# A change to a kernel

A Trainium2 kernel in raw Bass. Each change is traced through the code before it is run; then its result is given, and at the end why.

## The inputs

The reference program's inputs, by name, type and shape:

~~~text
x: float32 [8, 128, 128]
ctx_768: float32 [8, 128, 96]
mask_BxS_bf1: bool [8, 128]
mask_BxS2_bf1: bool [8, 128]
mask_BxS2_bk0: bool [8, 128]
L0_attn_Wq: float32 [128, 1024]
L0_attn_Wk: float32 [128, 1024]
L0_attn_Wv: float32 [128, 1024]
L0_attn_Wo: float32 [1024, 128]
L0_xattn_Wq: float32 [128, 512]
L0_xattn_Wk: float32 [96, 512]
L0_xattn_Wv: float32 [96, 512]
L0_xattn_Wout: float32 [512, 128]
L0_xattn_bout: float32 [128]
L0_ffn_router_w: float32 [8, 128]
L0_ffn_w1: float32 [8, 128, 512]
L0_ffn_b1: float32 [8, 512]
L0_ffn_w2: float32 [8, 512, 128]
L0_ffn_b2: float32 [8, 128]
L1_attn_Wq: float32 [16, 128, 64]
L1_attn_Wk: float32 [16, 128, 64]
L1_attn_Wv: float32 [16, 128, 64]
L1_attn_proj_w: float32 [128, 1024]
L1_attn_proj_b: float32 [128]
L1_xattn_Wq: float32 [128, 128]
L1_xattn_Wk: float32 [96, 128]
L1_xattn_Wv: float32 [96, 128]
L1_xattn_W_film_in: float32 [128, 256]
L1_xattn_b_film_in: float32 [256]
L1_xattn_W_film_out: float32 [128, 256]
L1_xattn_b_film_out: float32 [256]
L1_xattn_g_norm_in: float32 [128]
L1_xattn_b_norm_in: float32 [128]
L1_xattn_g_norm_out: float32 [128]
L1_xattn_b_norm_out: float32 [128]
L1_xattn_g_ffn: float32 [128]
L1_xattn_b_ffn: float32 [128]
L1_xattn_W1: float32 [128, 512]
L1_xattn_b1: float32 [512]
L1_xattn_W2: float32 [512, 128]
L1_xattn_b2: float32 [128]
L1_xattn_log_dt: float32 [128]
L1_xattn_A_re: float32 [128, 64]
L1_xattn_A_im: float32 [128, 64]
L1_xattn_C_re: float32 [128, 64]
L1_xattn_C_im: float32 [128, 64]
L1_xattn_D_skip: float32 [128]
L1_xattn_mod_gate: float32 []
L1_ffn_wqkv: float32 [2, 128, 1536]
L1_ffn_q_scale: float32 [2, 64]
L1_ffn_k_scale: float32 [2, 64]
L1_ffn_wo: float32 [2, 512, 128]
L1_ffn_ln_g: float32 [2, 128]
L1_ffn_ln_b: float32 [2, 128]
L1_ffn_w1: float32 [2, 128, 682]
L1_ffn_b1: float32 [2, 682]
L1_ffn_w2: float32 [2, 341, 128]
L1_ffn_b2: float32 [2, 128]
L2_attn_Wq: float32 [128, 128]
L2_attn_bq: float32 [128]
L2_attn_Wk: float32 [128, 128]
L2_attn_bk: float32 [128]
L2_attn_Wv: float32 [128, 128]
L2_attn_bv: float32 [128]
L2_attn_Wo: float32 [128, 128]
L2_attn_bo: float32 [128]
L2_attn_rel_k_emb: float32 [257, 8]
L2_attn_rel_v_emb: float32 [257, 8]
L2_xattn_Wq: float32 [128, 128]
L2_xattn_Wk: float32 [96, 128]
L2_xattn_Wv: float32 [96, 128]
L2_xattn_Wo: float32 [128, 128]
L2_ffn_gate_w: float32 [128, 8]
L2_ffn_w1: float32 [8, 128, 512]
L2_ffn_w2: float32 [8, 512, 128]
L3_attn_Wq_down: float32 [128, 1024]
L3_attn_Wk_down: float32 [128, 1024]
L3_attn_Wv_down: float32 [128, 1024]
L3_attn_Wq_up_c: float32 [64, 4]
L3_attn_Wq_up_e: float32 [64, 4]
L3_attn_Wk_up_c: float32 [64, 4]
L3_attn_Wk_up_e: float32 [64, 4]
L3_attn_Wv_up: float32 [64, 8]
L3_attn_Wc: float32 [128, 128]
L3_xattn_ln_x_g: float32 [96]
L3_xattn_ln_x_b: float32 [96]
L3_xattn_ln_l_g: float32 [128]
L3_xattn_ln_l_b: float32 [128]
L3_xattn_qn_g: float32 [64]
L3_xattn_kn_g: float32 [64]
L3_xattn_Wq: float32 [128, 128]
L3_xattn_Wkv: float32 [256, 96]
L3_xattn_Wlkv: float32 [256, 128]
L3_xattn_Wo: float32 [128, 128]
L3_xattn_bo: float32 [128]
L3_ffn_w_g: float32 [128, 8]
L3_ffn_c_fc: float32 [8, 128, 512]
L3_ffn_c_proj: float32 [8, 512, 128]
~~~

## The kernel

This version passes the check below. Parts that the changes do not touch are left out, as marked.

~~~python
import itertools
from contextlib import ExitStack
import numpy as np
import concourse.bass as bass
from concourse import mybir
LAYERS = (0, 1, 2, 3, 4, 5, 6, 7, 8, 9, 10, 11)
ALU = mybir.AluOpType
ACT = mybir.ActivationFunctionType
F32 = mybir.dt.float32
BF16 = mybir.dt.bfloat16
AX_X = mybir.AxisListType.X
ds = bass.ds
P = 128
B = 8
PAIRS = B // 2
D = 128
CTX = 96
BANK = 512
BIG = 3.0e38
FAR = 2.0 ** 100
class Marks:
    def __init__(self, sem, names, base=0):
        self.sem, self.names, self.now, self.base = sem, list(names), 0, base
# ... lines 24 to 42 left out
    def at(self, name, it=0):
        place = self.names.index(name)
        if isinstance(it, int) and it == self.last_turn:
            place -= sum(n in self.left_out for n in self.names[:place])
        return (it + 1) * len(self.names) + (self.base + place + 1)
class Core:
# ... lines 49 to 58 left out
    def count(self, name):
        if name not in self.counts:
            self.counts[name] = Count(self.sem(name))
        self.counts[name].base = self.counts[name].raised
        return self.counts[name]
    def loop_marks(self, name, names, loops):
        count = self.count(name)
        count.raised += (loops + 1) * len(names)
        return Marks(count.sem, names, count.base)
# ... lines 68 to 82 left out
        self.tensor, self.at = tensor, 0
    def take(self, *shape):
        n = int(np.prod(shape))
        ap = self.tensor[:, self.at:self.at + n]
        self.at += n
        assert self.at <= self.tensor.shape[1], self.at
        if len(shape) == 2:
            ap = ap.rearrange("p (a b) -> p a b", a=shape[0])
        if len(shape) == 3:
            ap = ap.rearrange("p (a b c) -> p a b c", a=shape[0], b=shape[1])
        return ap
def for_heads(bias, n=4):
    return bias.unsqueeze(1).broadcast_to([bias.shape[0], n, bias.shape[1]])
def layer_l0_xattn(core, tag, w):
    nc, ps, norm = core.nc, core.ps, NormInBlock(core)
    H, K = 8, 64
    CH = H * K // P
    S_BANKS, T_BANKS, F_BANKS, O_BANKS = (0, 1), (2, 3), (4, 5), (6, 7)
    c = Carve(core.scratch)
    wq, wk, wv = w.take(H * K), w.take(H * K), w.take(H * K)
    wo, bo = w.take(CH, D), w.take(D)
    kT, qT = c.take(CH, B * P), c.take(2 * CH, 2 * P).rearrange("p (r i) t -> p r i t", r=2)
# ... lines 105 to 111 stand in the diff
    (ones_set, x_out, biased, filled, emptied, scores, tops, shifted, turned, exped, valued, inverse, normed, added) = (
        core.count(n) for n in (
            "ones_set", "x_out", "x_biased", "bank_filled", "bank_emptied", "attn_scores", "attn_tops", "attn_shifted",
            "attn_turned", "attn_exped", "attn_valued", "attn_inverse", "attn_normed", "attn_added"))
    TURNS = range(-1, B + 2)
    first = [("k", 0, i) for i in range(CH)] + [("v", 0), ("q", 0, 0), ("q", 0, 1)]
# ... lines 118 to 128 stand in the diff
            nc.gpsimd.memset(vaug[:, :, :, K:K + 1], 1.0).then_inc(ones_set.sem, ones_set.up())
            for h in range(2):
                norm.pool(pool, h)
            pool.wait_ge(*core.w_loaded[tag])
            for h in range(2):
                pool.wait_ge(norm.xn.sem, norm.batch(norm.xn, B // 2 * (h + 1) - 1))
# ... lines 135 to 153 stand in the diff
                if kind == "k":
                    t = nc.tensor.matmul(out[:, :], wk[0:CTX, m * P:(m + 1) * P], core.ctxT[0:CTX, half(n)],
                                         start=True, stop=True)
                elif kind == "v":
# ... lines 158 to 163 left out
                t.then_inc(filled.sem, filled.up())
# ... lines 165 to 172 left out
            for n in TURNS:
                if 0 <= n < B:
                    for par in range(2):
# ... lines 176 to 178 left out
                        for i in range(CH):
                            t = nc.tensor.transpose(ps[T_BANKS[par]][:, i * P:(i + 1) * P],
                                                    shift[:, par, i * P:(i + 1) * P], core.ident[:, :])
# ... lines 182 to 188 stand in the diff
                                                 qT[rows(par), b // 2 % 2, i, b % 2 * P:(b % 2 + 1) * P],
                                                 kT[rows(par), i, b * P:(b + 1) * P], start=True, stop=True)
# ... lines 191 to 197 stand in the diff
                    t.then_inc(filled.sem, filled.up())
                for fill in ahead(n):
                    if fill == ("q", 2, 0):
# ... lines 201 to 207 stand in the diff
                    for par in range(2):
# ... lines 209 to 211 left out
                        for i in range(CH):
                            t = nc.tensor.matmul(ps[O_BANKS[par]][:, i * (K + 1):(i + 1) * (K + 1)], prob[:, CH * par + i, :],
                                                 vaug[:, n, 2 * i + par, :], start=True, stop=True)
                        t.then_inc(valued.sem, valued.up())
                if 0 <= n - 1 < B:
                    pe.wait_ge(normed.sem, normed.at(2 * (n - 1) + 1))
                    out = bank()
                    for i in range(CH):
                        t = nc.tensor.transpose(out[:, i * P:(i + 1) * P], o[:, (n - 1) % 2, i * P:(i + 1) * P],
                                                core.ident[:, :])
# ... lines 222 to 234 stand in the diff
                    a = nc.scalar.copy(vaug[:, n, :, 0:K], src[:, :].rearrange("p (h k) -> p h k", k=K))
                else:
                    a = nc.scalar.mul(qT[:, n % 2, 2 * m:2 * m + 2, :], src[:, :].rearrange("p (i t) -> p i t", i=2), K ** -0.5)
                a.then_inc(emptied.sem, emptied.up())
            core.load_table(ACT.Exp)
            for fill in first:
# ... lines 241 to 243 left out
                empty(*fill)
            for n in TURNS:
                if 0 <= n < B:
                    for par in range(2):
# ... lines 248 to 269 stand in the diff
                        nc.vector.tensor_reduce(top[:, par, :], by_head(ps[S_BANKS[par]][:, :]), AX_X, ALU.max, negate=True) \
                            .then_inc(tops.sem, tops.up())
                    for par in range(2):
                        dve.wait_ge(tops.sem, tops.at(2 * (n + 1) + par))
# ... lines 274 to 280 stand in the diff
                        nc.vector.reciprocal(inv[:, par, :], out[:, :, K]).then_inc(inverse.sem, inverse.up())
                    if n >= 2:
                        dve.wait_ge(filled.sem, filled.at(place["o", n - 2]))
                    for par in range(2):
                        dve.wait_ge(inverse.sem, inverse.at(2 * n + par))
                        out = ps[O_BANKS[par]][:, 0:CH * (K + 1)].rearrange("p (h k) -> p h k", k=K + 1)
                        nc.vector.tensor_tensor(o[:, n % 2, :].rearrange("p (i r k) -> p i r k", i=CH, r=2)[:, :, par, :],
                                                out[:, :, 0:K], inv[:, par, :].unsqueeze(2).broadcast_to([P, CH, K]),
# ... lines 289 to 291 left out
        self.sem, self.raised, self.base = sem, 0, 0
    def up(self, by=1):
        self.raised += by
        return by
    def at(self, n, by=1):
        return self.base + (n + 1) * by
class NormInBlock:
    EVENTS = ("stats", "aggr", "eps", "rstd", "xn", "turned")
    def __init__(self, core, src=None, out=None, earlier=None):
        self.core, self.nc = core, core.nc
        self.src, self.out = core.x if src is None else src, core.xn if out is None else out
# ... lines 303 to 305 left out
        self.stats, self.aggr, self.eps, self.rstd, self.xn, self.turned = counts
# ... lines 307 to 310 left out
    def dve_stats(self, dve, h):
        nc, core, half = self.nc, self.core, B // 2
        st, mv, ve = core.ln_st, core.ln_mv, core.ln_ve
        for b in range(half * h, half * h + half):
            nc.vector.bn_stats(st[:, b, :], self.src[:, b, :]).then_inc(self.stats.sem, self.stats.up())
        for b in range(half * h, half * h + half):
            dve.wait_ge(self.stats.sem, self.batch(self.stats, b))
            nc.vector.bn_aggr(mv[:, b, :], st[:, b, :]).then_inc(self.aggr.sem, self.aggr.up())
        dve.wait_ge(self.aggr.sem, self.batch(self.aggr, half * h + half - 1))
        nc.vector.tensor_scalar(ve[:, half * h:half * h + half], mv[:, half * h:half * h + half, 1], 1e-5, None,
                                ALU.add).then_inc(self.eps.sem, self.eps.up())
    def dve_xn(self, dve, h):
        core, half = self.core, B // 2
        dve.wait_ge(self.rstd.sem, self.half(self.rstd, h))
# ... lines 325 to 333 left out
    def pool(self, pool, h):
        core, half = self.core, B // 2
        pool.wait_ge(self.eps.sem, self.half(self.eps, h))
        rows = slice(half * h, half * h + half)
        self.nc.gpsimd.tensor_tensor(core.ln_rstd[:, rows], core.ln_ve[:, rows], core.ln_half[:, rows], ALU.pow) \
            .then_inc(self.rstd.sem, self.rstd.up())
# ... lines 340 to 345 left out
class SmallHeads:
# ... lines 347 to 349 left out
    def __init__(self, core, c, wo, more=None, o=None):
        self.core, self.nc, self.wo = core, core.nc, wo
# ... lines 352 to 359 left out
        self.oT, self.inv, self.o2 = m.take(BANK), m.take(2, 16), m.take(2, P)
# ... lines 361 to 369 left out
    def by_head(self, ap):
        return ap.rearrange("p (h k) -> p h k", h=4)
# ... lines 372 to 498 left out
    nc, ps, norm = core.nc, core.ps, NormInBlock(core)
# ... lines 500 to 504 left out
        core.count(n) for n in ("ones_set", "keys_made", "values_made", "keys_out", "keys_read",
                                                "keys_out1", "values_out", "x_out", "queries_made", "queries_out"))
# ... lines 507 to 578 left out
    nc, ps, norm = core.nc, core.ps, NormInBlock(core)
# ... lines 580 to 588 left out
        core.count(n) for n in ("ones_set", "eff_made", "eff_out", "x_out", "made", "rotated",
                                                "k_summed", "q_summed", "keys_out", "values_made", "values_out"))
# ... lines 591 to 697 left out
        self.core, self.nc, self.tag = core, core.nc, tag
# ... lines 699 to 701 left out
        self.picks, self.before = [c.take(B, 8) for _ in range(2)], [c.take(B, 8) for _ in range(2)]
# ... lines 703 to 705 left out
        at = 64 * n
# ... lines 707 to 739 left out
class RouteWithCapacity(Route):
    CAP = int(2 * 1.25 * B * P // 8)
# ... lines 742 to 751 left out
        nc, val, prob, before = self.nc, self.val, self.prob, self.before
# ... lines 753 to 780 left out
def mixture(core, tag, c, w1, w2, act_func, route, aside=None):
    nc, ps, x, norm = core.nc, core.ps, core.x, NormInBlock(core)
    other = None if aside is None else NormInBlock(core, aside, aside, earlier=norm)
    E, HC = 8, 4
# ... lines 785 to 789 left out
    x_out, up_made, up_out, down_made, added = (core.count(n) for n in (
# ... lines 791 to 811 left out
            def up(u):
                e, h = u // 2, u % 2
                if h == 0:
                    pe.wait_ge(loads[e % 2].sem, loads[e % 2].at(e // 2, 32))
                for i in range(HC):
                    if u > 0:
                        pe.wait_ge(up_out.sem, up_out.at((u - 1) * HC + i))
                    nc.tensor.matmul(ps[UP_BANKS[i]][:, :], wa[e % 2][:, i * P:(i + 1) * P], core.xnT[:, half(h)],
                                     start=True, stop=True).then_inc(up_made.sem, up_made.up())
# ... lines 821 to 884 left out
def dve_softmax(core, dve, link, prob, col, logits_done, shifted, exp_done, done):
# ... lines 886 to 889 left out
    nc.vector.tensor_tensor(prob, logits, over_experts(col), ALU.subtract).then_inc(shifted.sem, shifted.up())
# ... lines 891 to 913 left out
def layer_l0_ffn(core, tag, w, w1, w2):
    nc, ps, norm = core.nc, core.ps, NormInBlock(core)
    E, HC = 8, 4
    CAP = int(P * 2.0 / E) + 1
    N = B * CAP
    PARTS = ((0, 3), (3, 6), (6, 8))
    c = Carve(core.scratch)
    wr, b1, b2, tri, order = w.take(E), w.take(E, HC), w.take(E), w.take(P), w.take(CAP)
# ... lines 922 to 924 left out
    taken, yT = c.take(E, B, CAP), c.take(B, E, CAP)
    hT = [c.take(HC, N) for _ in range(2)]
    y = c.take(B, D)
    prob, col, mask, place = c.take(B, E), c.take(B), c.take(B, E), c.take(B, E)
# ... lines 929 to 933 left out
     weighed, gathered, copied, up, gelu, down, down_out, filled, emptied, spread, added) = (
        core.count(n) for n in (
            "route_chain", "route_logits", "route_shifted", "route_exp", "route_by_token", "route_by_expert",
            "route_chosen", "route_gates", "route_picks", "route_counts", "x_out", "rows_loaded", "attn_tops",
            "attn_shifted", "attn_scores", "qk_out", "attn_projected", "attn_exped", "attn_valued", "attn_outs",
            "bank_filled", "bank_emptied", "attn_turned", "attn_added"))
    turns = [("given", k, h) for k in range(3) for h in range(2)] + [("out", k, h) for k in range(3) for h in range(2)]
    at = {1: {0: turns[0], 1: turns[1]}, 2: {0: turns[2], 1: turns[3]}, 3: {0: turns[4], 1: turns[5]},
          5: {0: turns[6], 1: turns[7]}, 7: {0: turns[8], 1: turns[9]}, 9: {0: turns[10], 1: turns[11]}}
    spread_at = {6: 0, 8: 1, 10: 2}
    with nc.Block(tag, no_gpsimd_drain=True) as block:
# ... lines 945 to 952 left out
        @block.gpsimd
# ... lines 954 to 960 stand in the diff
                norm.pe(pe, h, OUT_BANKS[h])
# ... lines 962 to 980 left out
            fills = itertools.count()
            def turn(task):
                kind, k, h = task
                f = next(fills)
                if f > 0:
                    pe.wait_ge(emptied.sem, emptied.at(f - 1))
                first, last = PARTS[k]
                if kind == "given":
                    pe.wait_ge(weighed.sem, weighed.at(2 * h + 1))
                else:
                    pe.wait_ge(down_out.sem, down_out.at(last - 1))
                for i in range(4):
                    src = (scored if kind == "given" else yT)[:, 4 * h + i, first:last, :].rearrange("p e c -> p (e c)")
                    t = nc.tensor.transpose(ps[TURN_BANK][0:CAP * (last - first), i * P:(i + 1) * P], src,
                                            core.ident[:, :])
                t.then_inc(filled.sem, filled.up())
            for e in range(E + 3):
# ... lines 998 to 1005 left out
                if e in spread_at:
                    k = spread_at[e]
                    rows = slice(0, CAP * (PARTS[k][1] - PARTS[k][0]))
                    pe.wait_ge(emptied.sem, emptied.at(7 + 2 * k))
# ... lines 1010 to 1027 left out
        def _(act):
# ... lines 1029 to 1038 left out
            for e in range(E):
                if e >= 2:
                    act.wait_ge(down.sem, down.at(e - 2))
                for i in range(HC):
                    m = HC * e + i
                    act.wait_ge(up.sem, up.at(m))
                    nc.scalar.activation(hT[e % 2][:, i, :], ps[UP_BANKS[m % 3]][:, 0:N], ACT.Gelu,
                                         bias=b1[:, e, i:i + 1]).then_inc(gelu.sem, gelu.up())
        @block.vector
        def _(dve):
# ... lines 1049 to 1056 left out
            for r in range(CAP // 8 + 1):
                src = left if r else own
# ... lines 1059 to 1077 left out
            fills = itertools.count()
            def empty(task):
                kind, k, h = task
                f = next(fills)
                dve.wait_ge(filled.sem, filled.at(f))
                if kind == "out" and k > 0:
                    dve.wait_ge(spread.sem, spread.at(2 * (k - 1) + 1))
                rows = slice(0, CAP * (PARTS[k][1] - PARTS[k][0]))
                dst = given[k] if kind == "given" else y[rows]
                nc.vector.tensor_copy(flat(dst[:, 4 * h:4 * h + 4, :]), ps[TURN_BANK][rows, :]) \
                    .then_inc(emptied.sem, emptied.up())
# ... lines 1089 to 1098 left out
            for h in range(2):
                dve.wait_ge(spread.sem, spread.at(4 + h))
                xs = flat(core.x[:, 4 * h:4 * h + 4, :])
                nc.vector.tensor_tensor(xs, xs, ps[OUT_BANKS[h]][:, :], ALU.add).then_inc(added.sem, added.up())
def layer_l0_attn(core, tag, w):
    nc, ps, norm = core.nc, core.ps, NormInBlock(core)
    CH, K = 8, 64
# ... lines 1106 to 1110 left out
    K_BANKS, T_BANKS, U_BANKS, G_BANKS = (0, 1), (2, 3), (4, 5), (6, 7)
# ... lines 1112 to 1115 left out
     sums_act, heads_made, inverse, scaled, joined, joined_out, projected, added) = (
        core.count(n) for n in (
            "x_out", "keys_out1", "keys_out", "keys_made", "attn_tops", "attn_exped", "attn_turned", "qk_out",
            "exped_left", "queries_made", "queries_out", "attn_shifted", "attn_scores", "attn_inverse", "attn_normed",
            "attn_valued", "attn_outs", "attn_projected", "attn_added"))
# ... lines 1121 to 1265 left out
def layer_l1_attn(core, tag, w):
    nc, ps, norm = core.nc, core.ps, NormInBlock(core)
    H, K, UNITS, STEPS = 16, 64, B // 2, 2 * B
    S_BANKS, T_BANKS, F_BANKS, O_BANKS = (0, 1), (2, 3), (4, 5), (6, 7)
# ... lines 1270 to 1277 left out
    o, oT = c.take(2 * 4, P).rearrange("p (r j) d -> p r j d", r=2), c.take(H, P)
    yT, y = c.take(2, P), c.take(2, D)
    by_head = lambda ap: ap.rearrange("p (h k) -> p h k", k=P)
# ... lines 1281 to 1284 left out
     normed, added) = (
        core.count(n) for n in (
            "ones_set", "x_out", "bank_filled", "bank_emptied", "v_stored", "v_loaded0", "v_loaded1",
            "attn_scores", "attn_tops", "attn_shifted", "attn_turned", "attn_exped", "attn_valued", "attn_inverse",
            "attn_normed", "attn_added"))
# ... lines 1290 to 1296 left out
    order = []
# ... lines 1298 to 1301 left out
    place = {name: f for f, name in enumerate(order)}
# ... lines 1303 to 1331 left out
            def bank():
                f = next(fills)
                if f >= 2:
                    pe.wait_ge(emptied.sem, emptied.at(f - 2))
                return ps[F_BANKS[f % 2]]
# ... lines 1337 to 1420 left out
            def bank():
                f = next(fills)
                act.wait_ge(filled.sem, filled.at(f))
                return ps[F_BANKS[f % 2]]
            def empty(u, m):
                src = bank()
                if m < 4:
                    b = 2 * u + m // 2
                    if b >= 2 and m % 2 == 0:
                        act.wait_ge(stored.sem, stored.at(b - 2, 16))
                    a = nc.scalar.copy(vtok[:, b % 2, m % 2 * BANK:m % 2 * BANK + BANK], src[:, :])
                else:
                    dst, first, scale = (qT, 4 * (m - 4), K ** -0.5) if m < 8 else (kT, 4 * (m - 8), 1.0)
                    a = nc.scalar.mul(
                        dst[:, u % 2, :, :].rearrange("p s (t i) -> p s t i", i=H)[:, :, :, first:first + 4],
                        src[:, :].rearrange("p (i s t) -> p s t i", i=4, t=8), scale)
                a.then_inc(emptied.sem, emptied.up())
# ... lines 1438 to 1495 left out
        super().__init__(core, out=out)
        self.first, self.chained = core.count("norm_first"), core.count("chained")
    def pool(self, pool, h):
        core, tt, rows = self.core, self.nc.gpsimd.tensor_tensor, slice(B // 2 * h, B // 2 * (h + 1))
        var, ve, rstd, power = core.ln_mv[:, rows, 1], core.ln_ve[:, rows], core.ln_rstd[:, rows], core.ln_half[:, rows]
# ... lines 1501 to 1509 left out
def layer_l3_xattn(core, tag, w):
    nc, ps = core.nc, core.ps
    H, K, STEPS = 2, 64, B // 2
# ... lines 1513 to 1524 left out
    top, inv, o, oT = c.take(2, 2), c.take(4), c.take(2, P), c.take(2, P)
# ... lines 1526 to 1531 left out
    by_head = lambda ap: ap.rearrange("p (n k) -> p n k", k=K)
# ... lines 1533 to 1536 left out
     inverse, divided, turned_out, outT, projected, added) = (
        core.count(n) for n in (
            "ones_set", "qk_turned", "keys_out1", "keys_made", "values_made", "values_out", "squared", "reduced",
            "summed", "rooted", "united", "turned_half", "keys_out", "x_out", "x_biased", "qk_made", "made_squared",
            "made_reduced", "made_clamped", "made_rooted", "added_half", "keys_read", "queries_out", "queries_made",
            "qk_out", "attn_scores", "attn_tops", "attn_shifted", "attn_turned", "attn_exped", "attn_valued",
            "attn_inverse", "attn_normed", "attn_turned_out", "attn_outT", "attn_projected", "attn_added"))
# ... lines 1544 to 1779 left out
def layer_l2_attn(core, tag, w):
    nc, ps, norm = core.nc, core.ps, NormInBlock(core)
# ... lines 1782 to 1787 left out
    part, part_inv = w.take(2 * 16, 8).rearrange("p (u h) d -> p u h d", u=2), w.take(2, 16)
# ... lines 1789 to 1796 left out
        core.count(n) for n in ("ones_set", "x_out", "queries_made", "keys_made", "values_made", "masked_out",
                                "queries_out", "keys_read", "keys_out", "values_out", "rel_made", "rel_out_act",
                                "rel_out_dve", "x_biased", "relv_made", "relv_act", "relv_dve", "relv_back",
                                "relv_inverse", "relv_normed", "relv_summed"))
    half = lambda h: slice(h * BANK, h * BANK + BANK)
    with nc.Block(tag, no_gpsimd_drain=True) as block:
# ... lines 1803 to 1909 left out
        def _(act):
# ... lines 1911 to 1915 left out
            for i in range(4):
                nc.scalar.activation(qm[:, i, half(0)], ps[4][:, :], ACT.Identity, scale=of_four[:, i:i + 1],
                                     bias=bq[:, i:i + 1]).then_inc(masked_out.sem, masked_out.up())
# ... lines 1919 to 1997 left out
def layer_l1_ffn(core, tag, w):
    nc, ps = core.nc, core.ps
    DEPTH, HID, H, K, HF = 2, 341, 8, 64, D // 2
    WIDTHS = [P, P, HID - 2 * P]
    CHUNKS = len(WIDTHS)
    A_BANKS, T_BANKS, QK_BANKS, O_BANKS = (0, 1), (2, 3), (4, 5), (6, 7)
    Y_AT = 4 * (K + 1)
    NEXT_BANK, LAST_BANK, HANDS = A_BANKS[1], QK_BANKS[0], B + 1
# ... lines 2006 to 2008 left out
    res, xn2, xn2T, moved = c.take(B, D), c.take(2, D), c.take(B * P), c.take(2, HF)
    sq, unit_, turned, cosed, rotated = (c.take(2, BANK) for _ in range(5))
    qkT, shift, prob = c.take(2, 4, P), c.take(2, BANK), c.take(2, 4, P)
    vaug = c.take(3 * H, K + 1).rearrange("p (r h) d -> p r h d", r=3)
    squares, ss, rn, power = c.take(2 * H), c.take(2 * H), c.take(2 * H), c.take(2 * H)
# ... lines 2014 to 2020 stand in the diff
    for d in range(DEPTH):
        wqkv[d], wo[d], w1[d], w2[d] = w.take(3 * BANK), w.take(4, D), w.take(2 * HID), w.take(3, D)
        ba[d], bg[d], b2[d], lg[d], lb[d] = w.take(3), w.take(3), w.take(D), w.take(1), w.take(1)
        gains[d] = [w.take(K) for _ in range(4)]
    norm = NormInBlock(core, out=res)
    by_dim = lambda ap: ap.rearrange("p (h k) -> p h k", k=K)
    by_head = lambda ap: ap.rearrange("p (h k) -> p h k", k=P)
    half = lambda h: slice(h * BANK, h * BANK + BANK)
# ... lines 2029 to 2033 left out
     gelu_made, gated, down_made, biased, joined) = (
        core.count(n) for n in (
            "ones_set", "x_biased", "x_turned", "keys_out1", "x_out", "qk_made", "squared", "values_made", "values_out",
            "reduced", "summed", "rooted", "united", "turned_half", "added_half", "qk_turned", "qk_out", "attn_scores",
            "attn_tops", "attn_shifted", "attn_turned", "attn_exped", "attn_valued", "attn_inverse", "attn_normed",
            "attn_turned_out", "attn_outT", "attn_projected", "attn_added", "made_turned", "keys_out", "shift_dve",
            "made_reduced", "made_clamped", "made_rooted", "made_normed", "gated_up", "gated_gelu", "gated_gate",
            "gated_down", "shift_act", "gated_add"))
    chunk_at = lambda d, h, i: (2 * d + h) * CHUNKS + i
    hand_at = lambda d, n: d * HANDS + n
    with nc.Block(tag, no_gpsimd_drain=True) as block:
        @block.gpsimd
        def _(pool):
# ... lines 2047 to 2058 left out
            def rotate(d, g):
                for n in range(2):
# ... lines 2061 to 2064 left out
                                            sin.broadcast_to([P, H, 2, 32]), ALU.mult)
                    nc.gpsimd.tensor_tensor(by_dim(cosed[:, n, :]), by_dim(unit_[:, n, :]),
# ... lines 2067 to 2074 stand in the diff
                nc.gpsimd.tensor_tensor(part, part, b2[d].unsqueeze(1).broadcast_to([P, B // 2, D]), ALU.add) \
                    .then_inc(biased.sem, biased.up())
                if d == DEPTH - 1:
                    pool.wait_ge(biased.sem, biased.at(DEPTH + 2 * h))
                    xs = core.x[:, in_half(h), :]
                    nc.gpsimd.tensor_tensor(xs, xs, part, ALU.add).then_inc(biased.sem, biased.up())
# ... lines 2081 to 2096 left out
        def _(pe):
            def turn_x(d, h):
# ... lines 2099 to 2102 left out
                else:
                    pe.wait_ge(joined.sem, joined.at(2 * (d - 1) + h))
                    pe.wait_ge(taken.sem, taken.at(hand_at(d, -1)))
# ... lines 2106 to 2132 left out
            def score(d, b):
                g = 8 * d + b
                pe.wait_ge(values_out.sem, values_out.at(min(g + 1, 8 * d + 7)))
                if b >= 3:
                    pe.wait_ge(taken.sem, taken.at(hand_at(d, b - 3)))
# ... lines 2138 to 2193 left out
            def up(d, h, i):
                n, m = chunk_at(d, h, i), WIDTHS[i]
                if n >= 2:
                    pe.wait_ge(gated.sem, gated.at(n - 2))
                pe.wait_ge(taken.sem, taken.at(hand_at(d, (5, 8)[h])))
                for part in range(2):
                    mm = nc.tensor.matmul(ps[GATED_BANKS[h][i][part]][0:m, :],
                                          w1[d][:, part * HID + i * P:part * HID + i * P + m], xn2T[:, half(h)],
                                          start=True, stop=True)
                mm.then_inc(up_made.sem, up_made.up())
# ... lines 2204 to 2213 left out
            for d in range(DEPTH):
# ... lines 2215 to 2251 left out
                last = 8 * d + 7
# ... lines 2253 to 2265 left out
        def _(act):
            def low(d, h):
                turned_x = norm.half(norm.turned, h) if d == 0 else x_turned.at(2 * (d - 1) + h)
                act.wait_ge(norm.turned.sem if d == 0 else x_turned.sem, turned_x)
                nc.scalar.copy(core.xnT[0:HF, half(h)], ps[X_BANK[d][h]][0:HF, :]).then_inc(x_low.sem, x_low.up())
# ... lines 2271 to 2279 left out
            def copy_out(g):
                act.wait_ge(turned_out.sem, turned_out.at(g))
                nc.scalar.copy(oT.rearrange("p i t -> p (i t)"), ps[O_BANKS[0]][:, :]).then_inc(outT.sem, outT.up())
            def take(d, n, bank):
                act.wait_ge(handed.sem, handed.at(hand_at(d, n)))
                if n > 0:
                    a = nc.scalar.activation(xn2T[:, (n - 1) * P:n * P], ps[bank][:, HF:HF + P], ACT.Identity,
                                             bias=lb[d], scale=lg[d])
# ... lines 2288 to 2293 stand in the diff
                if n >= 2:
                    act.wait_ge(gated.sem, gated.at(n - 2))
                nc.scalar.activation(gl[0:m, n % 2, :], ps[GATED_BANKS[h][i][1]][0:m, :], ACT.Gelu, bias=bg[d][0:m, i:i + 1]) \
# ... lines 2297 to 2302 left out
            for d in range(DEPTH):
# ... lines 2304 to 2317 left out
                for s in range(B):
# ... lines 2319 to 2323 left out
                    if s + 2 < B:
# ... lines 2325 to 2330 stand in the diff
                        act.wait_ge(turned_s.sem, turned_s.at(2 * g + n))
                        nc.scalar.activation(prob[:, n, :, :], by_head(ps[T_BANKS[n]][:, :]), ACT.Exp) \
                            .then_inc(exped.sem, exped.up())
                    if s + 2 < B:
                        copy_values(g + 2)
# ... lines 2336 to 2348 stand in the diff
        @block.vector
        def _(dve):
            def high(d, h):
# ... lines 2352 to 2354 left out
                nc.vector.tensor_copy(by_token(core.xnT[HF:P, half(h)])[:, :, 1:P],
                                      by_token(ps[X_BANK[d][h]][HF:P, :])[:, :, 0:P - 1]).then_inc(x_high.sem, x_high.up())
# ... lines 2357 to 2373 left out
            def add(d, g):
# ... lines 2375 to 2377 left out
                nc.vector.tensor_tensor(res[:, g % 8, :], res[:, g % 8, :], ps[O_BANKS[1]][:, Y_AT:Y_AT + D], ALU.add) \
                    .then_inc(added.sem, added.up())
# ... lines 2380 to 2392 left out
            def measure(g):
                dve.wait_ge(taken.sem, taken.at(hand_at(g // 8, g % 8)))
                dve.wait_ge(added.sem, added.at(g))
                nc.vector.bn_stats(stats[:, 0, :], res[:, g % 8, 0:HF])
                nc.vector.bn_stats(stats[:, 1, :], moved[:, g % 2, :]).then_inc(counted.sem, counted.up())
# ... lines 2398 to 2411 stand in the diff
                nc.vector.scalar_tensor_tensor(out=hT[h][0:m, i, :], in0=ps[GATED_BANKS[h][i][0]][0:m, :],
                                               scalar=ba[d][0:m, i:i + 1], in1=gl[0:m, n % 2, :],
                                               op0=ALU.add, op1=ALU.mult).then_inc(gated.sem, gated.up())
            def join(d, h):
                dve.wait_ge(down_made.sem, down_made.at(2 * d + h))
                dve.wait_ge(biased.sem, biased.at(2 * d + h if d < DEPTH - 1 else DEPTH + 2 * h + 1))
                to = flat((res if d < DEPTH - 1 else core.x)[:, in_half(h), :])
# ... lines 2419 to 2424 left out
            for d in range(DEPTH):
# ... lines 2426 to 2440 left out
                for s in range(B):
                    g = 8 * d + s
                    if s + 1 < B:
# ... lines 2444 to 2451 stand in the diff
                        dve.wait_ge(scores.sem, scores.at(2 * g + n))
                        nc.vector.tensor_reduce(top[:, n, :], by_head(ps[A_BANKS[n]][:, :]), AX_X, ALU.max,
                                                negate=True).then_inc(tops.sem, tops.up())
                    for n in range(2):
                        dve.wait_ge(tops.sem, tops.at(2 * g + n))
                        nc.vector.tensor_tensor(by_head(shift[:, n, :]), by_head(ps[A_BANKS[n]][:, :]),
# ... lines 2458 to 2465 left out
                    if s >= 2:
# ... lines 2467 to 2482 stand in the diff
            join(DEPTH - 1, 1)
SSM = 64
TAPS = 16
SEGMENTS = P // TAPS
def conv_angles_act(core, act):
# ... lines 2488 to 2490 left out
    act.wait_ge(s.scaled, 1)
    nc.scalar.activation(s.er, s.ar, ACT.Exp).then_inc(s.exped, 1)
    act.wait_ge(s.scaled, 2)
    nc.scalar.activation(s.ang, s.ang, ACT.Sin).then_inc(s.sined, 1)
def conv_angles_dve(core, dve):
# ... lines 2496 to 2503 left out
    ts(s.ar, s.a_re, s.dt, None, ALU.mult).then_inc(s.scaled, 1)
# ... lines 2505 to 2511 left out
    ts(s.ang, s.ang, -3.1415925, 3.1415925, ALU.max, ALU.min).then_inc(s.scaled, 1)
# ... lines 2513 to 2518 left out
def conv_kernels(core, pool, part):
    nc, s = core.nc, core.ssm
    N, R, S = SSM, TAPS, SEGMENTS
# ... lines 2522 to 2540 left out
    if part == 0:
# ... lines 2542 to 2558 left out
            k, at = 2 * k, 1 - at
        q = pair(pw[:, at])
# ... lines 2561 to 2574 stand in the diff
    def __init__(self, core):
        c = Carve(core.sbuf("ssm_sb", [P, 10 * SSM + 3]))
# ... lines 2577 to 2585 left out
def top_attention(core, tag, c, spare, toe, wq, wk, wv, film, film_bias, gate, g_in, b_in, u, scale_out, shift_out):
    nc, ps, norm = core.nc, core.ps, NormInBlock(core)
    H, K, TOP = 4, 32, 32
# ... lines 2589 to 2596 left out
    var, rstd = c.take(B), c.take(B)
# ... lines 2598 to 2610 left out
    with nc.Block(tag, no_gpsimd_drain=True) as block:
        @block.sync
        def _(sp):
            sp.dma_start(core.conv_dram.ap(), core.conv_kp).then_inc(taps.sem, 16)
            sp.wait_ge(taps.sem, taps.base + 16)
            CHN = 16
            for n in range(D // CHN):
                src = bass.AP(tensor=core.conv_dram.ap().tensor, offset=n * CHN * 2 * P,
                              ap=[[1, P], [2 * P, CHN], [1, P]])
                sp.dma_start(toe[:, n * CHN:(n + 1) * CHN, :], src).then_inc(rows.sem, 16)
        @block.gpsimd
        def _(pool):
# ... lines 2623 to 2628 left out
            pool.wait_ge(norm.rstd.sem, norm.half(norm.rstd, 1))
# ... lines 2630 to 2633 left out
            for h in range(2):
                pool.wait_ge(norm.xn.sem, norm.batch(norm.xn, B // 2 * h + B // 2 - 1))
                part = u[:, in_half(h), :]
# ... lines 2637 to 2640 left out
            for t in TURNS:
                if 0 <= t - 1 < B:
# ... lines 2643 to 2646 left out
                    nc.gpsimd.tensor_tensor(e_left, e, e_left, ALU.subtract).then_inc(differed.sem, differed.up())
# ... lines 2648 to 2715 left out
        def _(act):
# ... lines 2717 to 2733 left out
            for t in TURNS:
                if 0 <= t - 1 < B:
# ... lines 2736 to 2739 left out
                    for h in range(H):
                        a = nc.scalar.activation(e_left[:, h, :], left[:, b % 2 * H + h, :], ACT.Exp,
                                                 bias=nmax[:, b % 2, h:h + 1], accum_out=tot_left[:, b % 2, h:h + 1])
                    a.then_inc(exped_left.sem, exped_left.up())
                if 0 <= t < B:
# ... lines 2745 to 2747 left out
                    for h in range(H):
                        a = nc.scalar.activation(e[:, h, :], s[:, t % 2 * H + h, :], ACT.Exp,
                                                 bias=nmax[:, t % 2, h:h + 1], accum_out=tot[:, t % 2, h:h + 1])
                    a.then_inc(exped.sem, exped.up())
                if 0 <= t - 2 < B:
# ... lines 2753 to 2757 left out
                    for n, out in enumerate((film_in[:, 0, :], scale_out[:, b, :])):
                        nc.scalar.activation(out, bank[:, n * P:(n + 1) * P], ACT.Identity, scale=gate,
                                             bias=core.ones[:, 0:1]).then_inc(film_out.sem, film_out.up())
# ... lines 2761 to 2827 left out
def state_space_out(core, tag, c, toe, u, scale_out, shift_out, w1, w2, b1, b2, gf, bf, g_out, b_out):
    nc, ps = core.nc, core.ps
    GROUPS, HC = D // 16, 4
# ... lines 2831 to 3051 left out
def build(nc, x_in, ctx_in, ctxk_in, masks_in, text_in, ssm_in, out, weights, experts):
    names = [LAYER_NAMES[n] for n in LAYERS]
    with ExitStack() as ctx:
# ... lines 3055 to 3082 left out
        core.conv_dram = nc.dram_tensor("conv_kernels", (P, 2 * P), F32, kind="Internal")
        core.v_dram = nc.dram_tensor("values", (2, P, 16 * 64), F32, kind="Internal")
# ... lines 3085 to 3180 left out
~~~

## The check

Each version is built for the chip and then run in the instruction-level simulator with its race detector on. The run must end, and the outputs must be finite and agree with the reference within bounds. A version can fail by a data race, a semaphore race, a deadlock, NaN or inf, wrong values, a read of memory that it has not written, or a refusal by the build. The simulator fills memory that was never written with NaN and refuses most reads of bytes that still belong to an earlier tile.

## Change 1, to the kernel above

~~~diff
--- before.py
+++ after.py
@@ -105,7 +105,7 @@
     vaug = c.take(B * H, K + 1).rearrange("p (b h) d -> p b h d", b=B)
     shift, prob = c.take(2, BANK), c.take(H, P)
     top, inv = c.take(2, CH), c.take(2, CH)
-    o, oT, y = c.take(2, BANK), c.take(2 * CH, P).rearrange("p (r i) t -> p r i t", r=2), c.take(2, D)
+    o, oT = c.take(2, BANK), c.take(2 * CH, P).rearrange("p (r i) t -> p r i t", r=2)
     by_head = lambda ap: ap.rearrange("p (h k) -> p h k", k=P)
     rows = lambda n: slice(K * n, K * n + K)
     half = lambda h: slice(h * BANK, h * BANK + BANK)
@@ -118,11 +118,12 @@
     def ahead(n):
         fills = [("q", (n + 3) // 2, (n + 3) % 2)] if n + 3 < B else []
         fills += [("k", 1, n + 1)] if n + 1 < CH else []
-        return fills + ([("v", n + 1)] if n + 1 < B else [])
+        return fills + ([("v", n + 1)] if 0 < n + 1 < B else [])
     order = list(first)
     for n in TURNS:
         order += ([("y", n - 2)] if 0 <= n - 2 < B else []) + ahead(n) + ([("o", n - 1)] if 0 <= n - 1 < B else [])
     place = {name: f for f, name in enumerate(order)}
+    emptied_at = {name: n for n, name in enumerate(name for name in order if name[0] != "y")}
     with nc.Block(tag, no_gpsimd_drain=True) as block:
         @block.gpsimd
         def _(pool):
@@ -135,19 +136,16 @@
                 xs = core.x[:, B // 2 * h:B // 2 * (h + 1), :]
                 nc.gpsimd.tensor_tensor(xs, xs, bo.unsqueeze(1).broadcast_to([P, B // 2, D]), ALU.add) \
                     .then_inc(biased.sem, biased.up())
-            for b in range(B):
-                pool.wait_ge(biased.sem, biased.at(b // (B // 2)))
-                pool.wait_ge(emptied.sem, emptied.at(place["y", b]))
-                xs = core.x[:, b, :]
-                nc.gpsimd.tensor_tensor(xs, xs, y[:, b % 2, :], ALU.add).then_inc(added.sem, added.up())
-            pool.wait_ge(added.sem, added.at(B - 1))
+            conv_kernels(core, pool, 1)
         @block.tensor
         def _(pe):
             fills = itertools.count()
             def bank():
                 f = next(fills)
-                if f >= 2:
-                    pe.wait_ge(emptied.sem, emptied.at(f - 2))
+                if f >= 2 and order[f - 2][0] == "y":
+                    pe.wait_ge(added.sem, added.at(order[f - 2][1]))
+                elif f >= 2:
+                    pe.wait_ge(emptied.sem, emptied.at(emptied_at[order[f - 2]]))
                 return ps[F_BANKS[f % 2]]
             def project(kind, n, m=0):
                 out = bank()
@@ -182,7 +180,7 @@
                         t.then_inc(turned.sem, turned.up())
                 if n + 1 < B:
                     b = n + 1
-                    pe.wait_ge(emptied.sem, emptied.at(max(place["q", b // 2, 1], place["k", b // 4, CH - 1])))
+                    pe.wait_ge(emptied.sem, emptied.at(max(emptied_at["q", b // 2, 1], emptied_at["k", b // 4, CH - 1])))
                     for i in range(CH):
                         for par in range(2):
                             t = nc.tensor.matmul(ps[S_BANKS[par]][:, i * P:(i + 1) * P],
@@ -191,7 +189,7 @@
                             if i == CH - 1:
                                 t.then_inc(scores.sem, scores.up())
                 if 0 <= n - 2 < B:
-                    pe.wait_ge(emptied.sem, emptied.at(place["o", n - 2]))
+                    pe.wait_ge(emptied.sem, emptied.at(emptied_at["o", n - 2]))
                     out = bank()
                     for i in range(CH):
                         t = nc.tensor.matmul(out[:, 0:D], oT[:, n % 2, i, :], wo[:, i, :], start=(i == 0), stop=(i == CH - 1))
@@ -201,7 +199,7 @@
                         pe.wait_ge(x_out.sem, x_out.at(1))
                     project(*fill)
                 if 0 <= n < B:
-                    pe.wait_ge(emptied.sem, emptied.at(place["v", n]))
+                    pe.wait_ge(emptied.sem, emptied.at(emptied_at["v", n]))
                     if n == 0:
                         pe.wait_ge(ones_set.sem, ones_set.at(0))
                         pe.wait_ge(x_out.sem, x_out.at(1))
@@ -222,13 +220,13 @@
                     t.then_inc(filled.sem, filled.up())
         @block.scalar
         def _(act):
-            fills = itertools.count()
-            def bank():
-                f = next(fills)
+            def bank(name):
+                f = place[name]
                 act.wait_ge(filled.sem, filled.at(f))
                 return ps[F_BANKS[f % 2]]
-            def empty(kind, n, m=0):
-                src = bank()
+            def empty(kind, n, *m):
+                src = bank((kind, n, *m))
+                m = m[0] if m else 0
                 if kind == "k":
                     a = nc.scalar.copy(kT[:, m, half(n)], src[:, :])
                 elif kind == "v":
@@ -248,22 +246,17 @@
                         act.wait_ge(turned.sem, turned.at(2 * n + par))
                         nc.scalar.activation(prob[:, CH * par:CH * par + CH, :], by_head(ps[T_BANKS[par]][:, :]), ACT.Exp) \
                             .then_inc(exped.sem, exped.up())
-                if 0 <= n - 2 < B:
-                    src = bank()
-                    if n - 2 >= 2:
-                        act.wait_ge(added.sem, added.at(n - 4))
-                    nc.scalar.copy(y[:, n % 2, :], src[:, 0:D]).then_inc(emptied.sem, emptied.up())
                 for fill in ahead(n):
                     empty(*fill)
                 if 0 <= n - 1 < B:
-                    nc.scalar.copy(oT[:, (n - 1) % 2, :, :], by_head(bank()[:, :])).then_inc(emptied.sem, emptied.up())
+                    nc.scalar.copy(oT[:, (n - 1) % 2, :, :], by_head(bank(("o", n - 1))[:, :])).then_inc(emptied.sem, emptied.up())
         @block.vector
         def _(dve):
             norm.dve(dve)
             dve.wait_ge(norm.turned.sem, norm.half(norm.turned, 1))
             dve.wait_ge(x_out.sem, x_out.at(0))
             nc.vector.tensor_copy(core.xnT[:, half(1)], ps[O_BANKS[1]][:, :]).then_inc(x_out.sem, x_out.up())
-            for n in range(-1, B):
+            for n in range(-1, B + 2):
                 if n + 1 < B:
                     for par in range(2):
                         dve.wait_ge(scores.sem, scores.at(2 * (n + 1) + par))
@@ -274,7 +267,13 @@
                         nc.vector.tensor_tensor(by_head(shift[:, par, :]), by_head(ps[S_BANKS[par]][:, :]),
                                                 top[:, par, :].unsqueeze(2).broadcast_to([P, CH, P]), ALU.add) \
                             .then_inc(shifted.sem, shifted.up())
-                if n >= 0:
+                if 0 <= n - 2 < B:
+                    f = place["y", n - 2]
+                    dve.wait_ge(filled.sem, filled.at(f))
+                    dve.wait_ge(biased.sem, biased.at((n - 2) // (B // 2)))
+                    xs = core.x[:, n - 2, :]
+                    nc.vector.tensor_tensor(xs, xs, ps[F_BANKS[f % 2]][:, 0:D], ALU.add).then_inc(added.sem, added.up())
+                if 0 <= n < B:
                     for par in range(2):
                         dve.wait_ge(valued.sem, valued.at(2 * n + par))
                         out = ps[O_BANKS[par]][:, 0:CH * (K + 1)].rearrange("p (h k) -> p h k", k=K + 1)
@@ -954,7 +953,8 @@
         def _(pool):
             for h in range(2):
                 norm.pool(pool, h)
-            conv_kernels(core, pool, 1)
+            pool.wait_ge(weighed.sem, weighed.at(3))
+            conv_kernels(core, pool, 2)
         @block.tensor
         def _(pe):
             for h in range(2):
@@ -2014,7 +2014,7 @@
     top, inv = c.take(2, 4), c.take(2, 4)
     o, oT = c.take(H, K), c.take(4, P)
     gl, hT = c.take(2, BANK), [c.take(CHUNKS, BANK) for _ in range(2)]
-    stats, mean_var, eps_var, rstd = c.take(2, 6), c.take(2), c.take(1), c.take(1)
+    stats, mean_var, eps_var, minus_mean, rstd, offset = c.take(2, 6), *(c.take(n) for n in (2, 1, 1, 1, 1))
     tables = [[c.take(K) for _ in range(4)] for _ in range(DEPTH)]
     base, shift_by_one = [w.take(K) for _ in range(4)], w.take(P)
     wqkv, wo, w1, w2, ba, bg, b2, lg, lb, gains = ([None] * DEPTH for _ in range(10))
@@ -2067,8 +2067,12 @@
                                             for_heads(tables[d][2 * n], H), ALU.mult) \
                         .then_inc(turned_half.sem, turned_half.up())
             def root(g):
-                pool.wait_ge(eps.sem, eps.at(g))
+                pool.wait_ge(eps.sem, eps.at(2 * g + 1))
+                if g > 0:
+                    pool.wait_ge(xn_made.sem, xn_made.at(2 * (g - 1) + 1))
                 nc.gpsimd.tensor_tensor(rstd, eps_var, power[:, 0:1], ALU.pow).then_inc(scaled.sem, scaled.up())
+                pool.wait_ge(scaled.sem, scaled.at(2 * g))
+                nc.gpsimd.tensor_tensor(offset, minus_mean, rstd, ALU.mult).then_inc(scaled.sem, scaled.up())
             def add_bias(d, h):
                 pool.wait_ge(xn_made.sem, xn_made.at(2 * (8 * d + 4 * h + 3) + 1))
                 part = res[:, in_half(h), :]
@@ -2288,6 +2292,15 @@
                 if n < B:
                     a = nc.scalar.copy(moved[:, n % 2, :], ps[bank][:, 0:HF])
                 a.then_inc(taken.sem, taken.up())
+            def scale(g):
+                act.wait_ge(scaled.sem, scaled.at(2 * g + 1))
+                act.wait_ge(added.sem, added.at(g))
+                if g >= 2:
+                    act.wait_ge(handed.sem, handed.at(hand_at((g - 2) // 8, (g - 2) % 8 + 1)))
+                act.wait_ge(taken.sem, taken.at(hand_at(g // 8, g % 8)))
+                for part, src in ((0, res[:, g % 8, 0:HF]), (HF, moved[:, g % 2, :])):
+                    nc.scalar.activation(xn2[:, g % 2, part:part + HF], src, ACT.Identity, bias=offset, scale=rstd) \
+                        .then_inc(xn_made.sem, xn_made.up())
             def gelu(d, h, i):
                 n, m = chunk_at(d, h, i), WIDTHS[i]
                 act.wait_ge(up_made.sem, up_made.at(n))
@@ -2325,6 +2338,8 @@
                         square(g + 2)
                     if s == 0 and d > 0:
                         low(d, 1)
+                    if s >= 3:
+                        scale(g - 3)
                     if s >= 1:
                         copy_out(g - 1)
                     for n in range(2):
@@ -2336,13 +2351,16 @@
                     if s >= 2:
                         take(d, s - 2, NEXT_BANK)
                 last = 8 * d + 7
+                scale(last - 2)
                 core.load_table(ACT.Gelu)
                 gelu(d, 0, 0)
                 copy_out(last)
                 take(d, 6, LAST_BANK)
                 gelu(d, 0, 1)
+                scale(last - 1)
                 gelu(d, 0, 2)
                 take(d, 7, LAST_BANK)
+                scale(last)
                 take(d, 8, LAST_BANK)
             for i in range(CHUNKS):
                 gelu(DEPTH - 1, 1, i)
@@ -2398,14 +2416,10 @@
                 dve.wait_ge(counted.sem, counted.at(g))
                 nc.vector.bn_aggr(mean_var, stats.rearrange("p a b -> p (a b)")).then_inc(aggregated.sem, aggregated.up())
                 dve.wait_ge(aggregated.sem, aggregated.at(g))
+                if g > 0:
+                    dve.wait_ge(scaled.sem, scaled.at(2 * (g - 1) + 1))
                 nc.vector.tensor_scalar(eps_var, mean_var[:, 1:2], 1e-5, None, ALU.add).then_inc(eps.sem, eps.up())
-            def scale(g):
-                dve.wait_ge(scaled.sem, scaled.at(g))
-                if g >= 2:
-                    dve.wait_ge(handed.sem, handed.at(hand_at((g - 2) // 8, (g - 2) % 8 + 1)))
-                for part, src in ((0, res[:, g % 8, 0:HF]), (HF, moved[:, g % 2, :])):
-                    nc.vector.tensor_scalar(xn2[:, g % 2, part:part + HF], src, mean_var[:, 0:1], rstd,
-                                            ALU.subtract, ALU.mult).then_inc(xn_made.sem, xn_made.up())
+                nc.vector.tensor_scalar(minus_mean, mean_var[:, 0:1], -1.0, None, ALU.mult).then_inc(eps.sem, eps.up())
             def gate(d, h, i):
                 n, m = chunk_at(d, h, i), WIDTHS[i]
                 dve.wait_ge(gelu_made.sem, gelu_made.at(n))
@@ -2444,8 +2458,6 @@
                         unite(g + 1)
                     if s >= 1:
                         divide(g - 1)
-                    if s >= 3:
-                        scale(g - 3)
                     if s >= 2:
                         add(d, g - 2)
                     for n in range(2):
@@ -2467,16 +2479,13 @@
                         measure(g - 2)
                 last = 8 * d + 7
                 divide(last)
-                scale(last - 2)
                 add(d, last - 1)
                 gate(d, 0, 0)
                 measure(last - 1)
                 gate(d, 0, 1)
                 add(d, last)
-                scale(last - 1)
                 measure(last)
                 gate(d, 0, 2)
-                scale(last)
                 join(d, 0)
             for i in range(CHUNKS):
                 gate(DEPTH - 1, 1, i)
@@ -2561,14 +2570,14 @@
         link(ts(q[1], q[1], -1.0, None, ALU.mult))
         for a in range(1, S):
             cmul(pair(wa[:, a]), pair(wa[:, a - 1]), q)
-    for a in range(2) if part == 0 else range(2, S):
+    for a in (range(0, 2), range(2, S - 1), range(S - 1, S))[part]:
         link(tt(prod, z, wa[:, a].unsqueeze(1).broadcast_to([P, R, 2 * N]), ALU.mult))
         h = N
         while h:
             out = prod[:, :, 0:h] if h > 1 else core.conv_kp[:, P - R * (a + 1):P - R * a][:, ::-1].unsqueeze(2)
             link(tt(out, prod[:, :, 0:h], prod[:, :, h:2 * h], ALU.add))
             h //= 2
-    if part == 1:
+    if part == 2:
         tap0 = core.conv_kp[:, P - 1:P]
         link(tt(tap0, tap0, s.skip, ALU.add))
 class StateSpace:
~~~

### Trace

1. Hunks in order.
- `layer_l0_xattn` carve: `y` (2×128) dropped.
- `ahead`: the `("v", n + 1)` fill now needs `0 < n + 1`; `emptied_at` numbers `order` without the "y" fills.
- Pool: the `x += y` loop and the closing `added` wait go; `conv_kernels(core, pool, 1)` comes in.
- PE `bank()`: waits on `added` when fill f−2 is "y", else on `emptied_at`.
- Three PE waits on `emptied` move from `place` to `emptied_at`.
- ACT `bank(name)` looks up `place`; `empty` takes `*m`.
- ACT "y" copy removed; the "o" copy uses `bank(("o", n - 1))`.
- DVE loop runs to `B + 2`; new add of `ps[F_BANKS[f % 2]][:, 0:D]` into `core.x`.
- `layer_l0_ffn` pool: wait `weighed.at(3)`, then conv part 2.
- `layer_l1_ffn`: `minus_mean`, `offset` added; `root` gains waits and a multiply; `scale` moves from DVE to ACT; `measure` raises `eps` twice.
- `conv_kernels`: three parts; `tap0` in part 2.

2. `order`, CH = 4, B = 8. `first` holds f0–3 k00..k03, f4 v0, f5 q00, f6 q01. Turn −1: q10, k10 (f7, f8); the repeated v0 is gone on PE, ACT and `order` alike, since all call `ahead`. Turn 0: q11, k11, v1 (9–11). Turn 1: q20, k12, v2, o0 (12–15). Turn 2: y0 (16), q21, k13, v3, o1 (17–20). Turn 3: y1 (21), q30, v4, o2 (22–24). Turn 8: y6, o7. Turn 9: y7. Do the keys resolve? `empty("v", 1)` builds `("v", 1)`, `empty("k", 0, 2)` builds `("k", 0, 2)`; both are in `place`. ACT raises `emptied` once per non-"y" fill in `order` sequence, so `emptied_at` is its count. The old v0 wait meant f9; it now means f4, written by the `first` loop.

3. Bank reuse. y0 is f16, bank 4. f18 (k13) reuses bank 4 and waits `added.at(0)`, raised by the DVE add itself. f17 waits `emptied_at[o0]`, bank 5. f16 waits `emptied_at[v2]` (f14), so ACT has left bank 4 before PE writes and DVE reads it; ACT next reads bank 4 after `filled.at(18)`. y1 is f21, bank 5, reused by f23 after `added.at(1)`. One PSUM input and one SBUF input on VectorE is legal.

4. Can the `added` waits cycle? DVE turn 2 needs scores(3), issued by PE in turn 2 before the y0 fill, then `filled.at(16)`, then adds, and only then waits on `valued` of turn 2. PE stalls at f18 until that add, and makes `valued` afterwards. `biased.at(0)` comes from Pool before its `conv_kernels` call and depends on the norm only. Turns 8 and 9 skip scores and divide, and add y6, y7; y7's fill waits on o7 emptied and, as f−2 = y6, `added.at(6)`. No cycle.

5. `core.x`: the Pool bias write is ordered before the add by `biased.at((n - 2) // 4)`; the norm reads precede the bias by the `norm.xn` wait. `oT` slot 0: y0 reads it at f16, o2's copy waits `filled.at(24)`, later in PE's matmul order. The removed Pool tail wait on `added.at(7)`: the last writer of `core.x` is now DVE; what the block's end drains is not printed.

6. `conv_kernels`, S = 8: part 0 takes a = 0, 1; part 1 a = 2..6; part 2 a = 7 and `tap0`. Every a is covered once. `tap0` is column 127, written by a = 0 in part 0. Part 1 now runs inside `layer_l0_xattn`. Where part 0 is called, where `prod` lives, what `link` waits for and what raises `weighed` are all left out. With `no_gpsimd_drain=True`, whether Pool's last conv write is finished at block end depends on `link`; the printed lines leave this undecided.

7. `layer_l1_ffn` counts. `measure(g)` raises `eps` at 2g, 2g+1; `root(g)` waits `eps.at(2g + 1)`. `root` raises `scaled` twice; ACT waits `scaled.at(2g + 1)`. `xn_made` is still raised twice per g, now by ACT alone, so `add_bias`'s index holds. The arithmetic is src·rstd − mean·rstd, the old value. `bias=offset, scale=rstd` are [128,1] SBUF pointers, the form `take` already prints with `lb[d]`, `lg[d]`; the Trainium skill, "ScalarE: Activation LUTs", allows pointer scale and bias and puts identity in every table set.

8. Single-slot scalars. `eps_var`, `minus_mean` of g are written after `scaled.at(2(g−1)+1)`, the end of root(g−1)'s reads. `rstd`, `offset` of g are written after `xn_made.at(2(g−1)+1)`, the end of scale(g−1)'s reads. The multiply reads `rstd` after `scaled.at(2g)`. Is `mean_var` rewritten too early? `bn_aggr(g+1)` overwrites what the two `tensor_scalar` of g read; the printed waits before it in `measure(g+1)` are on `taken`, `added` and `counted.at(g+1)`, and none on `eps`. In the old code `scale(g)` sat between, waiting on `scaled.at(g)`, and itself read `mean_var`. Between measure(g) and measure(g+1) DVE waits `taken.at(hand_at(.., g+1))`; step 9 tests what that implies.

9. Order on ACT, d = 0. s = 2: take(0,0); DVE measure(0). s = 3: scale(0) waits `scaled.at(1)`, then later take(0,1), whose issue follows that wait. measure(1) waits `taken` of hand 1, so root(0), and with it both `eps` increments of g = 0, precede `bn_aggr(1)`. Middle, s = 5: scale(2) precedes take(0,3), which gates measure(3). Tail: scale(5) precedes take 6 (measure(6)); scale(6) precedes take 7 (measure(7)). Across depths, scale(7) precedes take(1,0) (measure(8)). The suspicion closes for every g.

10. `scale` operands. `res` slot g is read after `added.at(g)`; `moved[g % 2]`, ACT's own write, after `taken.at(hand g)`. `xn2[g % 2]` is overwritten after hand (g−2)%8+1, which carried xn2(g−2) out. Is `moved` slot 0 overwritten by take(0,2) while scale(0) or measure(0) reads it? take(0,1) waits for hand 1, which transports xn2(0) into `xn2T[:, 0:P]`; PE's wait on `xn_made` for it is left out, but `xn_made`'s counts are unchanged and `add_bias` shows them in use. Hand 2 follows, and scale(0) follows measure(0) through `scaled`.

11. Cycles in the tail? scale(5) now stands before gelu(d,0,0). It needs root(5), from measure(5) at DVE s = 7 (take 5 at ACT s = 7) and scale(4) at s = 7. scale(6) needs measure(6): add(6), gate(d,0,0) after gelu(d,0,0), take 6, all earlier on ACT. scale(7) needs measure(7): gate(d,0,1), add(7) after copy_out(7), take 7. Hand 7 needs scale(6), hand 8 scale(7); each precedes its take. In the loop, scale(g−3) at step s depends only on step s−1 work of DVE. Pool's new wait on `xn_made` could stall `rotate`; Pool's call order is left out, yet root(g) already waited for measure(g), which follows the issue of scale(g−1).

12. Space: `y` frees 256 columns; two single columns are added to a carve of `core.scratch`, whose width is left out.

13. Weighing. No printed line gives a fault. The riskiest new access is the DVE read of F banks 4/5, closed by `filled.at(f)` and PE's `added.at(order[f - 2][1])`. Next come the single-slot `rstd`/`offset`, closed by the `xn_made` wait in `root`. The open risk is a race around the moved conv part 1 at the block's end. The forecast is a pass.

Verdict before the run: it passes the check (chance of passing: 70 in 100).

### Result

The version passed the check. It also gave the right result on a Trainium2 chip.

## Why change 1 passed

A near version deadlocked:

~~~text
DeadlockException: Deadlock detected!
simulate(): machine quiescent with 17 timeline(s) still parked — deadlock:
  core 0 I-1254: parked on SemWait { wait: SyncWait { sync_type: semaphore, id: 124, ant_name: Some("x_out"), wait_mode: sem_ge_imm, wait_value: Some(3), wait_reg: None }, receive_overhead_ns: 12 }
  core 0 I-1689: parked on SemWait { wait: SyncWait { sync_type: semaphore, id: 145, ant_name: Some("bank_filled"), wait_mode: sem_ge_imm, wait_value: Some(10), wait_reg: None }, receive_overhead_ns: 8 }
[cut]
~~~

From that version to this one:

~~~diff
--- before.py
+++ after.py
@@ -119,5 +119,5 @@
         fills = [("q", (n + 3) // 2, (n + 3) % 2)] if n + 3 < B else []
         fills += [("k", 1, n + 1)] if n + 1 < CH else []
-        return fills + ([("v", n + 1)] if n + 1 < B else [])
+        return fills + ([("v", n + 1)] if 0 < n + 1 < B else [])
     order = list(first)
     for n in TURNS:
~~~

The change makes ACT find a fill by name, `f = place[name]`, and makes PE wait on `emptied_at[order[f - 2]]`. The rule comes from the code: both are dicts over `order`, so a repeated name keeps only its last index. The guard `0 < n + 1 < B` keeps names unique.

Without it, `ahead(-1)` adds `("v", 0)` again: fills 4 and 9, so `place["v", 0]` is 9. Emptying the `first` list, ACT waits `filled.at(9)` for fill 4. That is value 10 at base 0, which matches `bank_filled` with `wait_value: Some(10)` at I-1689, likely this wait. PE cannot get there: fill 6 waits `emptied_at["v", 0]`, the tenth emptying, and ACT has done four. I-1254, parked on `x_out`, is likely an engine waiting for a copy behind ACT's stuck wait; that copy and both bases are not printed, and the printed waits `x_out.at(0)` and `x_out.at(1)` give 3 only with a base above 0.

The kernel before the change had the same repeat, but both `bank()` functions counted with `next(fills)`, and `place["v", 0]` served only PE's wait in turn 0, after fill 9. With the guard, v0 is fill 4 alone: ACT waits `filled.at(4)` and fill 6 waits `emptied.at(4)`.

The trace in hindsight. The forecast was right. Step 2 decided it: it listed `order` with "the repeated v0 is gone" and v0 at f4. It tested that keys resolve, not that they must be unique, and step 13 did not name the guard among the closing lines.

Step 4 has one false phrase: `biased.at(0)` "depends on the norm only". Pool also waits on `core.w_loaded[tag]` before the bias add; no cycle follows.

Steps 5, 6, 10, 11 and 12 rested on left-out lines. The pass settles them for this check: no race at the block's end around conv part 1, no stall from Pool's call order, and room in the carve.

To carry over. When a change replaces a running counter with a lookup by name into a schedule list, write the list out and check that every name occurs once, including the first turn, where a prologue and the loop may both issue the same item.
